# A change to a kernel

A Trainium2 kernel in raw Bass. Each change is traced through the code before it is run; then its result is given, and at the end why.

## The inputs

From the reference program:

~~~python
kernel_name = 'mk_vit_tower_d4_tok_img768_r4_4efa37'
~~~

The reference program's inputs, by name, type and shape:

~~~text
x: float32 [32, 3, 96, 96]
L0_tok_W: float32 [192, 768]
L0_tok_b: float32 [192]
L0_attn_pos_conv_w: float32 [192, 12, 128]
L0_attn_pos_conv_b: float32 [192]
L0_attn_ln0_g: float32 [192]
L0_attn_ln0_b: float32 [192]
L0_attn_Wq: float32 [12, 192, 192]
L0_attn_bq: float32 [12, 192]
L0_attn_Wk: float32 [12, 192, 192]
L0_attn_bk: float32 [12, 192]
L0_attn_Wv: float32 [12, 192, 192]
L0_attn_bv: float32 [12, 192]
L0_attn_Wo: float32 [12, 192, 192]
L0_attn_bo: float32 [12, 192]
L0_attn_ln1_g: float32 [12, 192]
L0_attn_ln1_b: float32 [12, 192]
L0_attn_W1: float32 [12, 192, 768]
L0_attn_b1: float32 [12, 768]
L0_attn_W2: float32 [12, 768, 192]
L0_attn_b2: float32 [12, 192]
L0_attn_ln2_g: float32 [12, 192]
L0_attn_ln2_b: float32 [12, 192]
L0_ffn_attn_q: float32 [4, 192, 768]
L0_ffn_attn_k: float32 [4, 192, 768]
L0_ffn_attn_v: float32 [4, 192, 768]
L0_ffn_attn_o: float32 [4, 768, 192]
L0_ffn_ffn_wi: float32 [4, 192, 768]
L0_ffn_ffn_wo: float32 [4, 768, 192]
L0_ffn_ln1: float32 [4, 192]
L0_ffn_ln2: float32 [4, 192]
L0_ffn_ln_f: float32 [192]
L0_ffn_rel_emb: float32 [32, 12]
L0_ffn_gate_w: float32 [2, 192, 8]
L0_ffn_moe_w1: float32 [2, 8, 192, 768]
L0_ffn_moe_w2: float32 [2, 8, 768, 192]
L1_attn_W_qkv: float32 [2304, 192]
L1_attn_W_out: float32 [192, 768]
L1_ffn_router_w: float32 [8, 192]
L1_ffn_router_b: float32 [8]
L1_ffn_expert_w: float32 [8, 192, 192]
L1_ffn_expert_b: float32 [8, 192]
L2_attn_W_attn: float32 [576, 192]
L2_attn_W_out: float32 [192, 192]
L2_attn_lambda_q1: float32 [8]
L2_attn_lambda_k1: float32 [8]
L2_attn_lambda_q2: float32 [8]
L2_attn_lambda_k2: float32 [8]
L2_ffn_gate_w: float32 [192, 8]
L2_ffn_gate_b: float32 [8]
L2_ffn_w1: float32 [8, 192, 768]
L2_ffn_b1: float32 [8, 768]
L2_ffn_w2: float32 [8, 768, 192]
L2_ffn_b2: float32 [8, 192]
L3_attn_W_qkv: float32 [192, 576]
L3_attn_b_qkv: float32 [576]
L3_ffn_router_w: float32 [16, 192]
L3_ffn_router_b: float32 [16]
L3_ffn_corr_bias: float32 [16]
L3_ffn_gWg: float32 [16, 192, 96]
L3_ffn_gbg: float32 [16, 96]
L3_ffn_gWu: float32 [16, 192, 96]
L3_ffn_gbu: float32 [16, 96]
L3_ffn_gWd: float32 [16, 96, 192]
L3_ffn_gbd: float32 [16, 192]
L3_ffn_sWg: float32 [192, 192]
L3_ffn_sbg: float32 [192]
L3_ffn_sWu: float32 [192, 192]
L3_ffn_sbu: float32 [192]
L3_ffn_sWd: float32 [192, 192]
L3_ffn_sbd: float32 [192]
~~~

## The kernel

This version passes the check below. Parts that the changes do not touch are left out, as marked.

~~~python
from contextlib import ExitStack, contextmanager
import numpy as np
import concourse.bass as bass
from concourse import mybir
F32 = mybir.dt.float32
I32 = mybir.dt.int32
ALU = mybir.AluOpType
ACT = mybir.ActivationFunctionType
AX = mybir.AxisListType
IMAGES, SIDE, PATCH, CHANNELS = 32, 96, 16, 3
LEN = (SIDE // PATCH) ** 2
GROUP = 3
TILE = GROUP * LEN
# ... lines 14 to 16 left out
DIM, FF = 192, 768
HALF = DIM // 2
BLOCKS = [[0, 1, 2, 3], [4, 5, 6, 7], [8, 9, 10]]
BLOCK_TILES = 4
FCH = FF // 128
# ... lines 22 to 24 left out
CONV_GROUPS, CONV_CH, CONV_K = 16, 12, 128
CONV_J = 9
CONV_BLOCKS = LEN // CONV_J
CONV_D = 2 * CONV_BLOCKS - 1
# ... lines 29 to 38 left out
class Loop:
    def __init__(self, sem, per, lead=0):
        self.sem, self.per, self.lead = sem, per, lead
    def at(self, turn, k):
        assert 1 - self.lead <= k <= self.per, (self.sem.name, k, self.per)
        return turn * self.per + (self.lead + k)
class Own:
    def __init__(self, sem):
        self.sem, self.n = sem, 0
# ... lines 48 to 56 left out
    for _ in range(3):
# ... lines 58 to 64 left out
def norm_stats(dve, own, S, tiles, src):
    for g in tiles:
        dve.bn_stats(S.stats[:, g, :], src[:, g, :]).then_inc(own.sem, own.up())
# ... lines 68 to 70 left out
def norm_scale(dve, own, S, tiles, eps, root=False):
# ... lines 72 to 83 left out
def norm_apply(dve, own, S, tiles, src, dst, done, gain=None, shift=None, root=False):
# ... lines 85 to 100 left out
    for g in tiles:
        signal(dve.scalar_tensor_tensor(dst[:, g, :], dst[:, g, :], S.rstd[:, g:g + 1], shift,
                                        ALU.mult, ALU.add))
def normalise(dve, own, S, tiles, src, dst, eps, gain=None, shift=None, root=False, done=None):
    norm_stats(dve, own, S, tiles, src)
    norm_scale(dve, own, S, tiles, eps, root)
# ... lines 107 to 113 stand in the diff
        self.scale = scale
        self.in_unit = 2 * per_bank
        self.units = chunks * in_chunk // self.in_unit
        self.width = per_bank * TILE
        self.outs = out_chunks // self.units
# ... lines 119 to 125 stand in the diff
        pe.wait_ge(ready.sem, ready.at(turn, g + 1))
        if g >= 2:
            pe.wait_ge(out.sem, out.at(turn, g - 1))
        for c in range(2):
            ins = pe.transpose(S.ps[0:HALF, 4 + g % 2, c * TILE:(c + 1) * TILE],
                               src[:, g, c * HALF:(c + 1) * HALF], S.ident[0:TILE, 0:TILE])
        ins.then_inc(done.sem, 1)
def act_transposed(act, S, A, turn, blk, done, out):
    for g in BLOCKS[blk]:
        act.wait_ge(done.sem, done.at(turn, g + 1))
        act.activation(S.xt[:, :, g * TILE:(g + 1) * TILE],
                       S.ps[0:HALF, 4 + g % 2, 0:2 * TILE].rearrange("p (c t) -> p c t", c=2),
                       ACT.Copy).then_inc(out.sem, 1)
def pe_queries_keys(pe, S, A, turn, blk, c):
    hd, tiles = A.heads, BLOCKS[blk]
    c0, cols = tiles[0] * TILE, len(tiles) * TILE
    if c == 0:
        pe.wait_ge(A.w_qkv.sem, A.w_qkv.at(turn, A.w_qkv.per))
        pe.wait_ge(A.xt_out.sem, A.xt_out.at(turn, tiles[-1] + 1))
# ... lines 145 to 150 stand in the diff
        for kc in range(2):
            ins = pe.matmul(S.ps[0:hd.rows, (2 * c + keys) % 4, 0:cols], w[:, kc, c * hd.rows:(c + 1) * hd.rows],
                            S.xt[:, kc, c0:c0 + cols], start=kc == 0, stop=kc == 1)
        ins.then_inc(A.pe_qk.sem, 1)
def pe_values(pe, S, A, turn, blk, emptied):
    hd, tiles = A.heads, BLOCKS[blk]
    n = tiles[0] * hd.v_tiles
    wide = hd.v_heads * hd.v_width // hd.v_tiles
    if blk:
        pe.wait_ge(A.o_out.sem, A.o_out.at(turn, tiles[0] * hd.units))
    else:
        free, at_turn, count = emptied
        pe.wait_ge(free.sem, free.at(at_turn, count))
    for g in tiles:
        for vt in range(hd.v_tiles):
            if n >= tiles[0] * hd.v_tiles + 2:
                pe.wait_ge(A.v_out.sem, A.v_out.at(turn, n - 1))
# ... lines 168 to 170 left out
            ins.then_inc(A.pe_v.sem, 1)
            n += 1
def pe_attend(pe, S, A, turn, blk, src):
    hd, tiles = A.heads, BLOCKS[blk]
    base, count = tiles[0] * hd.units, len(tiles) * hd.units
# ... lines 176 to 181 stand in the diff
                pe_project(pe, S, A, turn, blk - 1)
            else:
                for b in (1, 2):
                    pe_transpose(pe, S, A, turn, b, src, A.x_ready, A.pe_xt, A.xt_out)
        if s < count:
            n, lg, u = base + s, s // hd.units, s % hd.units
# ... lines 188 to 205 left out
        if s >= 3:
            r = s - 3
            lg, u = r // hd.units, r % hd.units
            pe.wait_ge(A.pt_out.sem, A.pt_out.at(turn, base + r + 1))
            if r == 0:
                pe.wait_ge(A.v_out.sem, A.v_out.at(turn, (tiles[-1] + 1) * hd.v_tiles))
                if blk:
                    pe.wait_ge(A.y_read.sem, A.y_read.at(turn, tiles[0]))
# ... lines 214 to 223 stand in the diff
def pe_attention(pe, S, A, turn, src, emptied):
    hd = A.heads
    pe_transpose(pe, S, A, turn, 0, src, A.x_ready, A.pe_xt, A.xt_out)
    for b in range(3):
        for c in range(2 if b else 0, hd.chunks):
# ... lines 229 to 232 left out
def pe_project(pe, S, A, turn, blk):
    hd, tiles = A.heads, BLOCKS[blk]
    pe.wait_ge(A.w_o.sem, A.w_o.at(turn, A.w_o.per))
    pe.wait_ge(A.o_out.sem, A.o_out.at(turn, (tiles[-1] + 1) * hd.units))
    if blk < 2:
        pe.wait_ge(A.v_out.sem, A.v_out.at(turn, (BLOCKS[blk + 1][-1] + 1) * hd.v_tiles))
    for lg, g in enumerate(tiles):
        if lg >= 2:
            pe.wait_ge(A.y_read.sem, A.y_read.at(turn, g - 1))
        for c in range(hd.out_chunks):
# ... lines 243 to 262 stand in the diff
def act_attend(act, S, A, turn, blk):
    hd, tiles = A.heads, BLOCKS[blk]
    base, count = tiles[0] * hd.units, len(tiles) * hd.units
    for s in range(count + 2):
        if s < count:
            act.wait_ge(A.s_max.sem, A.s_max.at(turn, base + s + 1))
            for h in range(hd.in_unit):
# ... lines 270 to 273 left out
        if s >= 2:
            r = s - 2
            act.wait_ge(A.pe_pt.sem, A.pe_pt.at(turn, base + r + 1))
            act.activation(S.pt[:, r % 2, 0:2 * hd.width].rearrange("p (b n) -> p b n", b=2),
                           S.ps[0:TILE, 4:6, 0:hd.width], ACT.Copy).then_inc(A.pt_out.sem, 1)
        if blk == 0 and s == 1:
# ... lines 280 to 312 stand in the diff
    wide = 2 * hd.width
    for s in range(count + 3):
        if s < count:
# ... lines 316 to 324 left out
            dve.tensor_reduce(S.nmax[:, s % 4, 0:hd.in_unit], p.rearrange("p (h t) -> p h t", t=TILE), AX.X, ALU.max,
                              negate=True).then_inc(A.s_max.sem, 1)
        if blk and s == 1:
            add(BLOCKS[blk - 1][:2])
        if s >= 3:
# ... lines 330 to 338 stand in the diff
            dve.reciprocal(S.recs[:, r % 4, 0:hd.in_unit], S.sums[:, r % 4, 0:hd.in_unit]).then_inc(own.sem, own.up())
            dve.wait_ge(own.sem, own.n)
            p = S.p[:, r % 4, 0:wide].rearrange("p (h t) -> p h t", t=TILE)
            dve.tensor_tensor(p, p, S.recs[:, r % 4, 0:hd.in_unit].unsqueeze(2).to_broadcast([TILE, hd.in_unit, TILE]),
# ... lines 343 to 347 left out
        if blk < 2 and count <= s < count + 2:
            dve_keys(dve, S, A, turn, blk + 1, s - count)
def dve_attention(dve, own, S, A, turn, add, norm):
# ... lines 351 to 358 stand in the diff
        for part in range(3):
            norm(BLOCKS[2], part)
def pe_hidden(pe, S, F, turn, blk, load_turn=None):
    tiles = BLOCKS[blk]
    c0, cols = tiles[0] * TILE, len(tiles) * TILE
    load_turn = turn if load_turn is None else load_turn
    pe.wait_ge(F.w_1.sem, F.w_1.at(load_turn, F.w_1.per))
# ... lines 366 to 372 left out
def pe_outputs(pe, S, F, turn, blk, emptied, load_turn=None):
    tiles = BLOCKS[blk]
    load_turn = turn if load_turn is None else load_turn
    pe.wait_ge(F.w_2.sem, F.w_2.at(load_turn, F.w_2.per))
    if blk == 0:
        free, at_turn, count = emptied
        pe.wait_ge(free.sem, free.at(at_turn, count))
    for lg, g in enumerate(tiles):
# ... lines 381 to 388 left out
def pe_ff(pe, S, F, turn, blk, emptied, load_turn=None):
# ... lines 390 to 405 left out
def act_ff(act, S, F, turn, blk, func):
    cols = len(BLOCKS[blk]) * TILE
    for m in range(FCH):
        act.wait_ge(F.pe_h.sem, F.pe_h.at(turn, blk * FCH + m + 1))
        bias = F.b1[:, m:m + 1] if F.b1 is not None else 0.0
        act.activation(S.h1[:, m, 0:cols], S.ps[:, m % 4, 0:cols], func, bias=bias).then_inc(F.h_out.sem, 1)
# ... lines 412 to 417 left out
def dve_top_mask(dve, own, S, R, mask, scores, E, K, n=TILES):
# ... lines 419 to 433 left out
def dve_route(dve, own, S, R, turn, E, K, bias=None, whole=True, eps=0.0):
    dve.wait_ge(R.logits_done.sem, R.logits_done.at(turn, 1))
    lg, ex, cw, mask, col = R.logits, R.ex, R.cw, R.mask, R.col
    src = S.ps[0:TILE, 4, 0:TILES * E].rearrange("p (g e) -> p g e", e=E)
    if bias is None:
        dve.tensor_copy(lg, src).then_inc(own.sem, own.up())
    else:
        dve.tensor_tensor(lg, src, bias.unsqueeze(1).to_broadcast([TILE, TILES, E]), ALU.add).then_inc(own.sem, own.up())
# ... lines 442 to 444 left out
    dve.tensor_reduce(col, lg, AX.X, ALU.max).then_inc(own.sem, own.up())
    dve.wait_ge(own.sem, own.n)
    dve.tensor_tensor(ex, lg, wide(col), ALU.subtract).then_inc(R.shifted.sem, 1)
# ... lines 448 to 471 left out
def router_buffers(nc, ctx, sem, prefix, E, per=1):
    R = Names()
    def sb(name, shape):
        return ctx.enter_context(nc.sbuf_tensor(prefix + name, shape, F32))
    R.gt, R.eq = sb("gt", [TILE, TILES * E * E])[:, :], sb("eq", [TILE, TILES * E * E])[:, :]
    R.before = sb("before", [TILE, E, E])
    R.logits, R.ex, R.cw, R.mask = (sb(n, [TILE, TILES, E])[:, :, :] for n in ("logits_sb", "ex", "cw", "top"))
    R.col = sb("col", [TILE, TILES])[:, :]
    R.logits_done, R.shifted, R.exped = (
        Loop(sem(prefix + n), per) for n in ("logits_done", "shifted", "exped"))
# ... lines 482 to 488 left out
def experts(nc, ctx, sem, prefix, biased):
    def sb(name, shape):
        return ctx.enter_context(nc.sbuf_tensor(prefix + name, shape, F32))
    def loop(name, per, lead=0):
        return Loop(sem(prefix + name), per, lead)
    pe_h, h_out, pe_y = loop("hidden", 3 * FCH), loop("hidden_out", 3 * FCH), loop("ff_done", TILES)
    y_read = loop("ff_read", TILES, lead=TILES)
    both = []
# ... lines 497 to 504 left out
def sp_expert(sp, F, w1, w2, b1=None):
# ... lines 506 to 511 left out
def stage_small_attention(nc, S, IN, layers=12):
    A, F = Names(), Names()
    with ExitStack() as ctx:
        sem = ctx.enter_context(stage_semaphores(nc))
        def sb(name, shape):
            return ctx.enter_context(nc.sbuf_tensor("sa_" + name, shape, F32))
        def loop(name, per, lead=0):
            return Loop(sem("sa_" + name), per, lead)
        hd = A.heads = SMALL
# ... lines 521 to 530 stand in the diff
        F.b1 = sb("b1", [128, FCH])
        F.w2 = sb("w2", [128, FCH, DIM])
        ln2 = sb("ln2", [TILE, 3 * DIM])
        A.kb = sb("keys_apart", [hd.rows, hd.chunks, BLOCK_TILES, hd.in_chunk * TILE])
        plus = sb("x_plus_bias", [TILE, TILES, DIM])
        total = sb("sum", [TILE, TILES, DIM])
        A.mask = lambda u: S.mask[:, 0:2 * hd.width].rearrange("p (b n) -> p b n", b=2)
        units = TILES * hd.units
# ... lines 539 to 544 stand in the diff
        A.pe_y, A.y_read, F.x_ready = loop("projected", TILES), loop("projected_read", TILES), loop("x1_ready", TILES)
        F.pe_xt, F.xt_out = loop("x1_turned", TILES), loop("xt1_out", TILES)
# ... lines 547 to 560 stand in the diff
            def load_1(t):
                sp.dma_start(F.w1[:, :, :], IN["a_w1"][t]).then_inc(F.w_1.sem, 16)
# ... lines 563 to 567 left out
            with sp.Fori(0, layers - 1) as t:
                sp.wait_ge(A.pe_y.sem, A.pe_y.at(t, TILES))
                sp.wait_ge(plus_ready.sem, plus_ready.at(t, 3))
# ... lines 571 to 578 left out
        def _(pe):
            with pe.Fori(0, layers) as t:
                pe_attention(pe, S, A, t, S.x, (F.y_read, t, 0))
# ... lines 582 to 588 stand in the diff
        def _(pool):
# ... lines 590 to 600 stand in the diff
                    add(BLOCKS[b], ln2[:, 0:DIM], plus_ready)
        @block.vector
        def _(dve):
            own = Own(own_dve)
            dve.nop().then_inc(A.x_ready.sem, TILES)
            dve.nop().then_inc(F.y_read.sem, TILES)
            with dve.Fori(0, layers) as t:
                dve.wait_ge(A.w_qkv.sem, A.w_qkv.at(t, A.w_qkv.per))
                def add(tiles):
                    blk = tiles[0] // BLOCK_TILES
                    dve.wait_ge(plus_ready.sem, plus_ready.at(t, blk + 1))
                    for g in tiles:
                        dve.wait_ge(A.pe_y.sem, A.pe_y.at(t, g + 1))
                        dve.tensor_tensor(total[:, g, :], S.ps[0:TILE, 6 + g % 2, 0:DIM], plus[:, g, :],
                                          ALU.add).then_inc(A.y_read.sem, 1)
                def norm(tiles, part):
# ... lines 617 to 621 left out
                    else:
                        dve.wait_ge(A.w_o.sem, A.w_o.at(t, A.w_o.per))
                        norm_apply(dve, own, S, tiles, total, S.x, F.x_ready.sem, ln1[:, 0:DIM], ln1[:, DIM:2 * DIM])
                dve_attention(dve, own, S, A, t, add, norm)
                dve.wait_ge(F.w_2.sem, F.w_2.at(t, F.w_2.per))
                for b in range(3):
                    dve.wait_ge(plus_ready.sem, plus_ready.at(t, 3 + b + 1))
# ... lines 629 to 635 left out
                dve.sem_clear(own.sem)
                own.restart()
# ... lines 638 to 648 stand in the diff
    A.wo = ctx.enter_context(nc.sbuf_tensor(prefix + "wo", [hd.out_rows, hd.out_chunks, DIM], F32))
# ... lines 650 to 664 stand in the diff
        dve.wait_ge(P.pe_y.sem, P.pe_y.at(turn, g + 1))
        dve.tensor_tensor(into[:, g, :], S.ps[0:TILE, bank or 6 + g % 2, 0:DIM], into[:, g, :],
                          ALU.add).then_inc(P.y_read.sem, 1)
    dve.wait_ge(P.y_read.sem, P.y_read.at(turn, tiles[-1] + 1))
def stage_large_attention(nc, S, IN, pairs=2):
    E, K = 8, 2
    layers = 2 * pairs
# ... lines 672 to 678 stand in the diff
        def loop(name, per, lead=0):
            return Loop(sem("la_" + name), per, lead)
        F.w1, F.b1, F.w2 = sb("w1", [HALF, 2, FF]), None, sb("w2", [128, FCH, DIM])
        bias = sb("position_bias", [TILE, 12 * TILE])
        gains = sb("gains", [TILE, 2 * layers + 1, DIM])
        normed = sb("normed", [TILE, TILES, DIM])
        A.mask = lambda u: bias[:, u * 2 * hd.width:(u + 1) * 2 * hd.width].rearrange("p (b n) -> p b n", b=2)
# ... lines 686 to 689 left out
        R = router_buffers(nc, ctx, sem, "la_r_", E)
# ... lines 691 to 694 left out
        own_dve = sem("la_dve_own")
        block = ctx.enter_context(nc.Block())
        @block.sync
        def _(sp):
            def load_expert(m, e):
                sp_expert(sp, M[e % 2], IN["b_m1"][m, e], IN["b_m2"][m, e])
            sp.dma_start(A.w[:, :, :], IN["b_qkv"][0]).then_inc(A.w_qkv.sem, 16)
            sp.dma_start(gains[:, :, :], IN["b_gains"]).then_inc(consts.sem, 16)
            sp.dma_start(S.hmask[:, :], IN["hmask64"]).then_inc(consts.sem, 16)
            sp.dma_start(bias[:, :], IN["b_bias"]).then_inc(consts.sem, 16)
            sp.dma_start(R.before[:, :, :], IN["before8"]).then_inc(consts.sem, 16)
            sp.dma_start(A.wo[:, :, :], IN["b_wo"][0]).then_inc(A.w_o.sem, 16)
# ... lines 707 to 710 left out
            for t in range(layers):
                more = t + 1 < layers
                if more:
                    sp.wait_ge(A.v_out.sem, A.v_out.at(t, TILES * hd.v_tiles))
                    sp.dma_start(A.w[:, :, :], IN["b_qkv"][t + 1]).then_inc(A.w_qkv.sem, 16)
                    sp.wait_ge(F.x_ready.sem, F.x_ready.at(t, TILES))
                    sp.dma_start(A.wo[:, :, :], IN["b_wo"][t + 1]).then_inc(A.w_o.sem, 16)
# ... lines 718 to 749 left out
        def _(act):
            with act.Fori(0, pairs) as p:
                for odd in range(2):
                    t = 2 * p + odd
                    act_attention(act, S, A, t)
                    act_turned_ff(act, S, A, F, t, ACT.Relu)
                act_route(act, S, R, p)
                with act.Fori(0, E // 2) as q:
                    for k in range(2):
                        for b in range(3):
                            act_ff(act, S, M[k], p * E + 2 * q + k, b, ACT.Gelu)
# ... lines 761 to 774 left out
                    def add(tiles):
                        dve_add_output(dve, S, A, t, S.x, tiles)
# ... lines 777 to 805 left out
            dve.wait_ge(own.sem, own.n)
SHARP = Heads(128, 6, 2, 2, 64, 6, 128, 12, 64, 2, 8.0)
# ... lines 808 to 814 stand in the diff
        block = ctx.enter_context(nc.Block())
        @block.sync
        def _(sp):
            sp.dma_start(A.w[:, :, :], IN[prefix + "qkv"]).then_inc(A.w_qkv.sem, 16)
            sp.dma_start(S.hmask[:, :], IN["hmask64"]).then_inc(small, 16)
            sp.dma_start(A.wo[:, :, :], IN[prefix + "wo"]).then_inc(A.w_o.sem, 16)
        @block.tensor
        def _(pe):
            pe_attention(pe, S, A, 0, S.x, (A.x_ready, 0, TILES))
        @block.scalar
        def _(act):
            act_attention(act, S, A, 0)
        @block.vector
        def _(dve):
            own = Own(own_dve)
            for b in range(3):
                normalise(dve, own, S, BLOCKS[b], S.h, S.x, 1e-5, done=A.x_ready.sem)
            dve.wait_ge(small, 16)
            def add(tiles):
                dve_add_output(dve, S, A, 0, S.h, tiles)
            dve_attention(dve, own, S, A, 0, add, None)
def stage_difference_attention(nc, S, IN, prefix="d_"):
# ... lines 837 to 839 left out
    with ExitStack() as ctx:
        sem = ctx.enter_context(stage_semaphores(nc))
        A = Names()
        def sb(name, shape):
            return ctx.enter_context(nc.sbuf_tensor(prefix + name, shape, F32))
        def loop(name, per):
            return Loop(sem(prefix + name), per)
        w, wo = sb("qkv", [HALF, 2, 3 * DIM]), sb("wo", [HALF, 2, DIM])
# ... lines 848 to 852 left out
        both = sb("difference", [TILE, 2, PAIRS])
# ... lines 854 to 856 left out
        A.x_ready, A.pe_xt, A.xt_out = loop("x_ready", TILES), loop("x_turned", TILES), loop("xt_out", TILES)
# ... lines 858 to 862 left out
        A.pe_y, A.y_read = loop("projected", TILES), loop("projected_read", TILES)
        own_dve = sem(prefix + "dve_own")
        block = ctx.enter_context(nc.Block())
        @block.sync
        def _(sp):
            sp.dma_start(w[:, :, :], IN[prefix + "qkv"]).then_inc(w_loaded.sem, 16)
            sp.dma_start(wo[:, :, :], IN[prefix + "wo"]).then_inc(w_loaded.sem, 16)
            sp.dma_start(lam[:, :, :], IN[prefix + "lambda"]).then_inc(small.sem, 16)
# ... lines 871 to 923 left out
        def _(pool):
            for g in range(TILES):
                pool.wait_ge(diff.sem, diff.at(0, g + 1))
                if g >= 2:
                    pool.wait_ge(y_ready.sem, y_ready.at(0, g - 1))
                weights = both[:, g % 2, :].rearrange("p (q k) -> p q k", k=NH).unsqueeze(2).to_broadcast([TILE, NH, 2 * HD, NH])
                values = qkv[:, g % 2, 2 * DIM:].rearrange("p (k d) -> p d k", d=2 * HD).unsqueeze(1).to_broadcast(
                    [TILE, NH, 2 * HD, NH])
                pool.tensor_tensor(vprod[:, g % 2, :, :].rearrange("p (q d) k -> p q d k", d=2 * HD), weights, values,
                                   ALU.mult).then_inc(vprods.sem, 1)
# ... lines 934 to 988 left out
class Mixture:
    def __init__(self, nc, ctx, sem, prefix, E, outputs, bias_width=None):
        def sb(name, shape):
            return ctx.enter_context(nc.sbuf_tensor(prefix + name, shape, F32))
        def loop(name, per, lead=0):
            return Loop(sem(prefix + name), per, lead)
        self.E, self.outputs = E, outputs
        self.R = router_buffers(nc, ctx, sem, prefix + "r_", E)
# ... lines 997 to 1040 left out
def stage_two_layer_experts(nc, S, IN, prefix="f_"):
    E, K = 8, 2
    with ExitStack() as ctx:
        sem = ctx.enter_context(stage_semaphores(nc))
# ... lines 1045 to 1047 left out
        block = ctx.enter_context(nc.Block())
        @block.sync
        def _(sp):
            X.sp_small(sp, IN, prefix, "before8")
            for e in range(2):
                sp_expert(sp, M[e], IN[prefix + "w1"][e], IN[prefix + "w2"][e], IN[prefix + "b1"][e])
            with sp.Fori(0, E // 2 - 1) as q:
                for k in range(2):
                    sp.wait_ge(F.y_read.sem, F.y_read.at(2 * q + k, TILES))
                    e = 2 * q + 2 + k
                    sp_expert(sp, M[k], IN[prefix + "w1"][e], IN[prefix + "w2"][e], IN[prefix + "b1"][e])
        @block.tensor
        def _(pe):
            X.pe_start(pe, S)
            X.pe_bias(pe, S)
            pe.wait_ge(X.y_read.sem, X.y_read.at(0, TILES))
            with pe.Fori(0, E // 2) as q:
                for k in range(2):
                    for b in range(3):
                        pe_ff(pe, S, M[k], 2 * q + k, b, (F.y_read, 2 * q + k, 0), load_turn=q)
        @block.scalar
        def _(act):
            X.act_start(act, S)
            act_route(act, S, X.R, 0)
            X.act_bias(act, S)
            with act.Fori(0, E // 2) as q:
                for k in range(2):
                    act.wait_ge(M[k].w_1.sem, M[k].w_1.at(q, 32))
                    for b in range(3):
                        act_ff(act, S, M[k], 2 * q + k, b, ACT.Gelu)
# ... lines 1078 to 1092 left out
def stage_linear_experts(nc, S, IN, prefix="e_"):
    E, K = 8, 2
    with ExitStack() as ctx:
        sem = ctx.enter_context(stage_semaphores(nc))
# ... lines 1097 to 1102 left out
        block = ctx.enter_context(nc.Block())
        @block.sync
        def _(sp):
            X.sp_small(sp, IN, prefix, "before8")
            sp.dma_start(w[:, :, :, :], IN[prefix + "w"]).then_inc(loaded, 16)
        @block.tensor
        def _(pe):
            X.pe_start(pe, S)
            X.pe_bias(pe, S)
            pe.wait_ge(X.y_read.sem, X.y_read.at(0, TILES))
            pe.wait_ge(loaded, 16)
            with pe.Fori(0, E) as e:
                for g in range(TILES):
                    if g != 1:
                        pe.wait_ge(Y.y_read.sem, Y.y_read.at(e, max(g - 1, 0)))
                    for kc in range(2):
                        ins = pe.matmul(S.ps[0:TILE, 6 + g % 2, 0:DIM], S.xt[:, kc, g * TILE:(g + 1) * TILE],
                                        w[:, kc, e, :], start=kc == 0, stop=kc == 1)
                    ins.then_inc(Y.pe_y.sem, 1)
        @block.scalar
        def _(act):
            X.act_start(act, S)
            act_route(act, S, X.R, 0)
            X.act_bias(act, S)
        @block.vector
        def _(dve):
            own = Own(X.own_sem)
            dve.nop().then_inc(Y.y_read.sem, TILES)
            for b in range(3):
                normalise(dve, own, S, BLOCKS[b], S.h, S.x, 1e-5, done=X.x_ready.sem)
            dve.wait_ge(X.small.sem, X.small.at(0, 64))
            X.R.cw = X.cw[:, :, 0:E]
            dve_route(dve, own, S, X.R, 0, E, K, bias=X.router_bias[:, :], eps=1e-9)
            dve.nop().then_inc(X.cw_ready.sem, 1)
            dve_add_output(dve, S, X, 0, S.h, range(TILES))
            with dve.Fori(0, E) as e:
                dve_add_scaled(dve, S, Y, e, S.h, lambda g: X.cw[:, g, bass.ds(e, 1)], range(TILES))
            dve.wait_ge(Y.y_read.sem, Y.y_read.at(E - 1, TILES))
def allocate(nc, ctx):
    S = Names()
    def sb(name, shape, dt=F32):
        return ctx.enter_context(nc.sbuf_tensor(name, shape, dt))
    S.h = sb("residual", [TILE, TILES, DIM])
    S.x = sb("inner", [TILE, TILES, DIM])
    S.xt = sb("inner_T", [HALF, 2, TOKENS])
    S.ident = sb("identity", [128, 128])
    S.mask = sb("images_apart", [TILE, 6 * TILE])
    S.hmask = sb("head_mask", [128, 12])
    S.stats = sb("stats", [TILE, TILES, 6])
    S.meanvar = sb("meanvar", [TILE, TILES, 2])
    S.rstd = sb("rstd", [TILE, TILES])
    S.small = sb("small", [TILE, 2, TILES])
    S.smalli = sb("smalli", [TILE, TILES], I32)
    S.qt = sb("queries_T", [128, FCH, BLOCK_TILES * TILE])
    S.v = sb("values", [TILE, BLOCK_TILES, FF])
    S.ot = sb("heads_T", [128, FCH, BLOCK_TILES * TILE])
    S.h1 = sb("hidden_T", [128, FCH, BLOCK_TILES * TILE])
    S.p = sb("probs", [TILE, 4, 6 * TILE])
    S.pt = sb("probs_T", [TILE, 2, 6 * TILE])
    S.nmax = sb("nmax", [TILE, 4, 6])
    S.sums = sb("sums", [TILE, 4, 6])
    S.recs = sb("recs", [TILE, 4, 6])
    S.ps = ctx.enter_context(nc.psum_tensor("ps", [128, 8, BANK], F32))
    return S
def stage_start(nc, S, IN):
# ... lines 1168 to 1184 stand in the diff
        sem = ctx.enter_context(stage_semaphores(nc))
        A = Names()
        def sb(name, shape):
            return ctx.enter_context(nc.sbuf_tensor("t_" + name, shape, F32))
        def loop(name, per):
            return Loop(sem("t_" + name), per)
        patches = (S.qt, S.ot, S.h1)
        w, bias, ln0 = sb("w", [128, FCH, DIM]), sb("bias", [TILE, DIM]), sb("ln0", [TILE, 2 * DIM])
# ... lines 1193 to 1201 left out
        A.pe_y, A.y_read = loop("embedded", TILES), loop("embedded_read", TILES)
# ... lines 1203 to 1205 left out
        own_dve = sem("t_dve_own")
        block = ctx.enter_context(nc.Block())
        def groups(t, q):
            rows = t.rearrange("(g c) (j n) -> g (c j) n", c=CONV_CH, j=CONV_J)
# ... lines 1210 to 1213 left out
        def _(sp):
            sp.dma_start(w[:, :, :], IN["t_w"]).then_inc(w_loaded.sem, 16)
            sp.dma_start(bias[:, :], IN["t_bias"]).then_inc(w_loaded.sem, 16)
# ... lines 1217 to 1304 left out
def stage_decay_attention(nc, S, IN, prefix="h_"):
    with ExitStack() as ctx:
        sem = ctx.enter_context(stage_semaphores(nc))
        A = Names()
        def sb(name, shape):
            return ctx.enter_context(nc.sbuf_tensor(prefix + name, shape, F32))
        def loop(name, per):
            return Loop(sem(prefix + name), per)
        w, qkb, vb, decay = sb("qkv", [HALF, 2, 3 * DIM]), sb("qk_bias", [HALF, 4]), sb("v_bias", [TILE, DIM]), sb("decay", [TILE, TILE])
        st = sb("scores_T", [TILE, 2, TILE])
        loaded = loop("loaded", 64)
        A.x_ready, A.pe_xt, A.xt_out = loop("x_ready", TILES), loop("x_turned", TILES), loop("xt_out", TILES)
        qk_done, qk_out, v_done, v_out = loop("qk_done", 12), loop("qk_out", 12), loop("v_done", TILES), loop("v_out", TILES)
        s_done, s_out = loop("scores_done", TILES), loop("scores_out", TILES)
        A.pe_y, A.y_read = loop("out_done", TILES), loop("out_read", TILES)
        own_dve = sem(prefix + "dve_own")
        block = ctx.enter_context(nc.Block())
        @block.sync
        def _(sp):
            for dst, name in ((w[:, :, :], "qkv"), (qkb[:, :], "qk_bias"), (vb[:, :], "v_bias"), (decay[:, :], "decay")):
                sp.dma_start(dst, IN[prefix + name]).then_inc(loaded.sem, 16)
        @block.tensor
        def _(pe):
# ... lines 1328 to 1331 left out
            for b, tiles in enumerate(BLOCKS):
                c0, cols = tiles[0] * TILE, len(tiles) * TILE
# ... lines 1334 to 1366 left out
        def _(act):
            for b in range(3):
                act_transposed(act, S, A, 0, b, A.pe_xt, A.xt_out)
            act.wait_ge(loaded.sem, loaded.at(0, 64))
            for b, tiles in enumerate(BLOCKS):
                for m in range(4):
                    act.wait_ge(qk_done.sem, qk_done.at(0, 4 * b + m + 1))
                    act.activation(S.qt[0:HALF, m, 0:len(tiles) * TILE], S.ps[0:HALF, m, 0:len(tiles) * TILE],
                                   ACT.Identity, bias=qkb[:, m:m + 1]).then_inc(qk_out.sem, 1)
# ... lines 1376 to 1393 left out
def stage_gated_experts(nc, S, IN, prefix="i_"):
    E, G, GROUPS, K, ALL = 16, 4, 2, 4, 18
    STEPS = 6
    with ExitStack() as ctx:
        sem = ctx.enter_context(stage_semaphores(nc))
        X = Mixture(nc, ctx, sem, prefix, E, ALL, bias_width=2 * E)
        R = X.R
        def sb(name, shape):
            return ctx.enter_context(nc.sbuf_tensor(prefix + name, shape, F32))
        def loop(name, per, lead=0):
            return Loop(sem(prefix + name), per, lead)
# ... lines 1405 to 1412 left out
        block = ctx.enter_context(nc.Block())
# ... lines 1414 to 1417 left out
        def _(sp):
            X.sp_small(sp, IN, prefix, "before16")
            for k in range(2):
                sp.dma_start(w[k][:, :], IN[prefix + "w"][k]).then_inc(w_loaded[k].sem, 16)
            with sp.Fori(0, ALL // 2 - 1) as q:
                for k in range(2):
                    sp.wait_ge(pe_y.sem, pe_y.at(q, (k + 1) * TILES))
                    sp.dma_start(w[k][:, :], IN[prefix + "w"][2 * q + 2 + k]).then_inc(w_loaded[k].sem, 16)
        @block.tensor
        def _(pe):
# ... lines 1428 to 1430 left out
            with pe.Fori(0, ALL // 2) as q:
                for s in range(STEPS + 1):
                    if s < STEPS:
                        k, tiles = s // 3, BLOCKS[s % 3]
                        c0, cols = tiles[0] * TILE, len(tiles) * TILE
# ... lines 1436 to 1453 left out
        def _(act):
            X.act_start(act, S)
            act.wait_ge(R.shifted.sem, R.shifted.at(0, 1))
            act.activation(R.ex, R.ex, ACT.Sigmoid).then_inc(R.exped.sem, 1)
            X.act_bias(act, S)
            with act.Fori(0, ALL // 2) as q:
                for s in range(STEPS):
                    k, cols = s // 3, len(BLOCKS[s % 3]) * TILE
                    act.wait_ge(gu_done.sem, gu_done.at(q, s + 1))
                    act.activation(silu[:, s % 2, 0:cols], S.ps[0:HALF, 2 * (s % 2), 0:cols], ACT.Silu,
                                   bias=w[k][:, 3 * DIM:3 * DIM + 1]).then_inc(silu_out.sem, 1)
        @block.vector
        def _(dve):
# ... lines 1467 to 1473 left out
            bias = X.router_bias
# ... lines 1475 to 1491 left out
       [TILE, TILES * G, E // G]), ALU.mult).then_inc(own.sem, own.up())
# ... lines 1493 to 1508 left out
            with dve.Fori(0, ALL // 2) as q:
                for s in range(STEPS + 1):
                    if s < STEPS:
                        k, cols = s // 3, len(BLOCKS[s % 3]) * TILE
# ... lines 1513 to 1529 left out
        sem = ctx.enter_context(stage_semaphores(nc))
        stored = sem("stored")
        block = ctx.enter_context(nc.Block())
        @block.sync
        def _(sp):
            whole = TILES - 1
            sp.dma_start(out[0:whole * GROUP].rearrange("(g b) l d -> (b l) g d", b=GROUP),
                         S.h[:, 0:whole, :]).then_inc(stored, 16)
            left = IMAGES - whole * GROUP
            sp.dma_start(out[whole * GROUP:IMAGES].rearrange("b l d -> (b l) d"), S.h[0:left * LEN, whole, :]).then_inc(stored, 16)
            sp.wait_ge(stored, 32)
# ... lines 1541 to 1544 left out
        S = allocate(nc, ctx)
# ... lines 1546 to 1559 left out
def rows_of(w, rows):
    *lead, k, n = w.shape
    return np.ascontiguousarray(np.moveaxis(w.reshape(*lead, k // rows, rows, n), -3, -2))
def spread(v):
    return np.broadcast_to(v[..., None, :], (*v.shape[:-1], TILE, v.shape[-1])).copy()
def lay_out(i):
# ... lines 1566 to 1571 left out
    rows = np.arange(128)
    o["hmask16"] = (rows[:, None] // 16 == np.arange(12)[None, :]).astype(f)
    o["hmask64"] = (rows[:, None] // 64 == np.arange(12)[None, :]).astype(f)
# ... lines 1575 to 1585 stand in the diff
    o["a_w2"] = rows_of(a["W2"], 128)
    o["a_ln2"] = np.concatenate([spread(a[k]) for k in ("b2", "ln2_g", "ln2_b")], -1)
    b = {k[7:]: v for k, v in i.items() if k.startswith("L0_ffn_")}
    o["b_qkv"] = np.concatenate([rows_of(b[k], HALF) for k in ("attn_q", "attn_k", "attn_v")], -1)
    o["b_wo"] = rows_of(b["attn_o"], 128)
    o["b_w1"], o["b_w2"] = rows_of(b["ffn_wi"], HALF), rows_of(b["ffn_wo"], 128)
# ... lines 1592 to 1645 left out
    apart = np.arange(CONV_D) - (CONV_BLOCKS - 1)
# ... lines 1647 to 1663 left out
~~~

## The check

Each version is built for the chip and then run in the instruction-level simulator with its race detector on. The run must end, and the outputs must be finite and agree with the reference within bounds. A version can fail by a data race, a semaphore race, a deadlock, NaN or inf, wrong values, a read of memory that it has not written, or a refusal by the build. The simulator fills memory that was never written with NaN and refuses most reads of bytes that still belong to an earlier tile.

## Change 1, to the kernel above

~~~diff
--- before.py
+++ after.py
@@ -107,7 +107,8 @@
     norm_apply(dve, own, S, tiles, src, dst, done, gain, shift, root)
 class Heads:
     def __init__(self, rows, chunks, in_chunk, per_bank, slot, out_chunks, out_rows, v_heads, v_width, v_tiles,
-                 scale):
+                 scale, shared=False):
+        self.shared = shared
         self.rows, self.chunks, self.in_chunk, self.per_bank = rows, chunks, in_chunk, per_bank
         self.slot, self.out_chunks, self.out_rows = slot, out_chunks, out_rows
         self.v_heads, self.v_width, self.v_tiles = v_heads, v_width, v_tiles
@@ -119,7 +120,8 @@
     def bank(self, unit, i):
         first = unit * self.in_unit + i * self.per_bank
         return first // self.in_chunk, first % self.in_chunk * TILE
-SMALL = Heads(96, 2, 6, 3, 32, 4, 96, 12, 16, 1, 16 ** -0.5)
+SPREAD = HALF + 16
+SMALL = Heads(96, 2, 6, 3, SPREAD, 2, 96, 12, 16, 1, 16 ** -0.5, shared=True)
 LARGE = Heads(128, 6, 2, 2, 64, 6, 128, 12, 64, 2, 1.0)
 def pe_transpose(pe, S, A, turn, blk, src, ready, done, out):
     for g in BLOCKS[blk]:
@@ -145,6 +147,7 @@
     if c >= 2:
         pe.wait_ge(A.q_out.sem, A.q_out.at(turn, blk * hd.chunks + c - 1))
         pe.wait_ge(A.k_out.sem, A.k_out.at(turn, blk * hd.chunks + c - 1))
+        pe.wait_ge(A.k_spread.sem, A.k_spread.at(turn, blk * hd.chunks + c - 1))
     elif blk:
         pe.wait_ge(A.s_read.sem, A.s_read.at(turn, tiles[0] * hd.units - 1 + c))
     for keys, w in enumerate((A.wq, A.wk)):
@@ -176,6 +179,7 @@
     pb, w = hd.per_bank, hd.width
     pe.wait_ge(A.q_out.sem, A.q_out.at(turn, (blk + 1) * hd.chunks))
     pe.wait_ge(A.k_out.sem, A.k_out.at(turn, (blk + 1) * hd.chunks))
+    pe.wait_ge(A.k_spread.sem, A.k_spread.at(turn, (blk + 1) * hd.chunks))
     for s in range(count + 3):
         if s == 2:
             if blk:
@@ -214,10 +218,15 @@
             if r >= 2:
                 pe.wait_ge(A.o_out.sem, A.o_out.at(turn, base + r - 1))
             for h in range(2 * pb):
-                vh, j, i = u * 2 * pb + h, h % pb, h // pb
-                ins = pe.matmul(S.ps[j * hd.slot:(j + 1) * hd.slot, 6 + r % 2, i * TILE:(i + 1) * TILE],
-                                S.v[:, lg, vh * hd.slot:(vh + 1) * hd.slot], S.pt[:, r % 2, h * TILE:(h + 1) * TILE],
-                                start=True, stop=True)
+                turned = S.pt[:, r % 2, h * TILE:(h + 1) * TILE]
+                if hd.shared:
+                    v0 = u * SPREAD * hd.in_unit + h * hd.rows
+                    ins = pe.matmul(S.ps[0:hd.rows, 6 + r % 2, 0:TILE], A.v[:, lg, v0:v0 + hd.rows], turned,
+                                    start=h == 0, stop=h == 2 * pb - 1)
+                else:
+                    vh, j, i = u * 2 * pb + h, h % pb, h // pb
+                    ins = pe.matmul(S.ps[j * hd.slot:(j + 1) * hd.slot, 6 + r % 2, i * TILE:(i + 1) * TILE],
+                                    A.v[:, lg, vh * hd.slot:(vh + 1) * hd.slot], turned, start=True, stop=True)
             ins.then_inc(A.pe_o.sem, 1)
         if blk < 2 and count <= s < count + 2:
             pe_queries_keys(pe, S, A, turn, blk + 1, s - count)
@@ -243,20 +252,28 @@
             ins = pe.matmul(S.ps[0:TILE, 6 + lg % 2, 0:DIM], S.ot[0:hd.out_rows, c, lg * TILE:(lg + 1) * TILE],
                             A.wo[:, c, :], start=c == 0, stop=c == hd.out_chunks - 1)
         ins.then_inc(A.pe_y.sem, 1)
-def act_queries(act, S, A, turn, blk, c):
+def act_queries_keys(act, S, A, turn, blk, c):
     hd, cols = A.heads, len(BLOCKS[blk]) * TILE
     act.wait_ge(A.pe_qk.sem, A.pe_qk.at(turn, (blk * hd.chunks + c) * 2 + 1))
     src, dst = S.ps[0:hd.rows, 2 * c % 4, 0:cols], S.qt[0:hd.rows, c, 0:cols]
     ins = act.activation(dst, src, ACT.Identity, bias=A.bq[:, c:c + 1]) if A.biased else \
         act.activation(dst, src, ACT.Copy)
     ins.then_inc(A.q_out.sem, 1)
+    act.wait_ge(A.pe_qk.sem, A.pe_qk.at(turn, (blk * hd.chunks + c) * 2 + 2))
+    src = S.ps[0:hd.rows, (2 * c + 1) % 4, 0:cols].rearrange("p (g t) -> p g t", t=TILE)
+    for j in range(hd.in_chunk // 2):
+        dst = A.kb[:, c, 0:len(BLOCKS[blk]), j * TILE:(j + 1) * TILE]
+        head = S.hmask[0:hd.rows, j:j + 1]
+        ins = act.activation(dst, src, ACT.Identity, scale=head, bias=A.bk_spread[:, c * 6 + j:c * 6 + j + 1]) \
+            if A.biased else act.activation(dst, src, ACT.Copy, scale=head)
+    ins.then_inc(A.k_spread.sem, 1)
 def act_values(act, S, A, turn, blk):
     hd, tiles = A.heads, BLOCKS[blk]
     heads = hd.v_heads // hd.v_tiles
     for n in range(tiles[0] * hd.v_tiles, (tiles[-1] + 1) * hd.v_tiles):
         act.wait_ge(A.pe_v.sem, A.pe_v.at(turn, n + 1))
         lg, vt = n // hd.v_tiles - tiles[0], n % hd.v_tiles
-        slots = S.v[:, lg, 0:hd.v_heads * hd.slot].rearrange("p (h d) -> p h d", d=hd.slot)
+        slots = A.v[:, lg, 0:hd.v_heads * hd.slot].rearrange("p (h d) -> p h d", d=hd.slot)
         act.activation(slots[:, vt * heads:(vt + 1) * heads, 0:hd.v_width],
                        S.ps[0:TILE, 6 + n % 2, 0:heads * hd.v_width].rearrange("p (h d) -> p h d", h=heads),
                        ACT.Copy).then_inc(A.v_out.sem, 1)
@@ -280,33 +297,25 @@
             for b in (1, 2):
                 act_transposed(act, S, A, turn, b, A.pe_xt, A.xt_out)
         if blk < 2 and s >= count:
-            act_queries(act, S, A, turn, blk + 1, s - count)
+            act_queries_keys(act, S, A, turn, blk + 1, s - count)
 def act_attention(act, S, A, turn):
     act_transposed(act, S, A, turn, 0, A.pe_xt, A.xt_out)
     for b in range(3):
         for c in range(2 if b else 0, A.heads.chunks):
-            act_queries(act, S, A, turn, b, c)
-        if not A.biased:
-            act_values(act, S, A, turn, b)
+            act_queries_keys(act, S, A, turn, b, c)
+        act_values(act, S, A, turn, b)
         act_attend(act, S, A, turn, b)
 def dve_keys(dve, S, A, turn, blk, c):
     hd, tiles = A.heads, BLOCKS[blk]
     dve.wait_ge(A.pe_qk.sem, A.pe_qk.at(turn, (blk * hd.chunks + c) * 2 + 2))
     src = S.ps[0:hd.rows, (2 * c + 1) % 4, 0:len(tiles) * TILE].rearrange("p (g t) -> p g t", t=TILE)
-    for j in range(hd.in_chunk):
+    for j in range(hd.in_chunk // 2, hd.in_chunk):
         dst = A.kb[:, c, 0:len(tiles), j * TILE:(j + 1) * TILE]
         if A.biased:
             ins = dve.tensor_scalar(dst, src, A.bk[:, c:c + 1], S.hmask[0:hd.rows, j:j + 1], ALU.add, ALU.mult)
         else:
             ins = dve.tensor_scalar(dst, src, S.hmask[0:hd.rows, j:j + 1], None, ALU.mult)
     ins.then_inc(A.k_out.sem, 1)
-def dve_values(dve, S, A, turn, blk):
-    hd = A.heads
-    for lg, g in enumerate(BLOCKS[blk]):
-        dve.wait_ge(A.pe_v.sem, A.pe_v.at(turn, g + 1))
-        dst = S.v[:, lg, 0:hd.v_heads * hd.slot].rearrange("p (h d) -> p h d", d=hd.slot)[:, :, 0:hd.v_width]
-        dve.tensor_tensor(dst, S.ps[0:TILE, 6 + g % 2, 0:DIM].rearrange("p (h d) -> p h d", d=hd.v_width),
-                          A.bv.rearrange("p (h d) -> p h d", d=hd.v_width), ALU.add).then_inc(A.v_out.sem, 1)
 def dve_attend(dve, own, S, A, turn, blk, add, norm):
     hd, tiles = A.heads, BLOCKS[blk]
     base, count = tiles[0] * hd.units, len(tiles) * hd.units
@@ -330,9 +339,11 @@
             r = s - 3
             lg, u = r // hd.units, r % hd.units
             dve.wait_ge(A.pe_o.sem, A.pe_o.at(turn, base + r + 1))
-            dve.tensor_copy(S.ot[0:hd.out_rows, u * hd.outs:(u + 1) * hd.outs, lg * TILE:(lg + 1) * TILE],
-                            S.ps[0:hd.out_rows, 6 + r % 2, 0:hd.outs * TILE].rearrange("p (c t) -> p c t", t=TILE)
-                            ).then_inc(A.o_out.sem, 1)
+            dst = S.ot[0:hd.out_rows, u * hd.outs:(u + 1) * hd.outs, lg * TILE:(lg + 1) * TILE]
+            src = S.ps[0:hd.out_rows, 6 + r % 2, 0:hd.outs * TILE].rearrange("p (c t) -> p c t", t=TILE)
+            ins = dve.tensor_scalar(dst, src, A.bv[:, u:u + 1], None, ALU.add) if A.biased else \
+                dve.tensor_copy(dst, src)
+            ins.then_inc(A.o_out.sem, 1)
         if 1 <= s <= count:
             r = s - 1
             dve.wait_ge(A.p_exp.sem, A.p_exp.at(turn, base + r + 1))
@@ -351,8 +362,6 @@
     for b in range(3):
         for c in range(2 if b else 0, A.heads.chunks):
             dve_keys(dve, S, A, turn, b, c)
-        if A.biased:
-            dve_values(dve, S, A, turn, b)
         dve_attend(dve, own, S, A, turn, b, add, norm)
     add(BLOCKS[2])
     if norm is not None:
@@ -521,10 +530,10 @@
         A.biased = True
         gate = sb("qkv", [HALF, 2, 3 * DIM])
         A.wq, A.wk, A.wv = gate[:, :, 0:DIM], gate[:, :, DIM:2 * DIM], gate[:, :, 2 * DIM:3 * DIM]
-        qkb = sb("qk_bias", [HALF, 4])
-        A.bq, A.bk = qkb[:, 0:2], qkb[:, 2:4]
-        vo_bias = sb("vo_bias", [TILE, 2 * DIM])
-        A.bv = vo_bias[:, 0:DIM]
+        qkvb = sb("qkv_bias", [HALF, 18])
+        A.bq, A.bk, A.bv, A.bk_spread = qkvb[:, 0:2], qkvb[:, 2:4], qkvb[:, 4:6], qkvb[:, 6:18]
+        o_bias = sb("o_bias", [TILE, DIM])
+        A.v = sb("values_apart", [TILE, BLOCK_TILES, 12 * SPREAD])
         A.wo = sb("wo", [hd.out_rows, hd.out_chunks, DIM])
         ln1 = sb("ln1", [TILE, 2 * DIM])
         F.w1 = sb("w1", [HALF, 2, FF])
@@ -539,6 +548,7 @@
         A.w_qkv, A.w_o, F.w_1, F.w_2 = loop("qkv_loaded", 48), loop("wo_loaded", 32), loop("w1_loaded", 32), loop("w2_loaded", 32)
         A.x_ready, A.pe_xt, A.xt_out = loop("x_ready", TILES), loop("x_turned", TILES), loop("xt_out", TILES)
         A.pe_qk, A.q_out, A.k_out = loop("qk_done", 6 * hd.chunks), loop("q_out", 3 * hd.chunks), loop("k_out", 3 * hd.chunks)
+        A.k_spread = loop("k_spread", 3 * hd.chunks)
         A.pe_v, A.v_out = loop("v_done", TILES), loop("v_out", TILES)
         A.pe_s, A.s_read, A.s_max, A.p_exp = (loop(n, units) for n in ("scores", "scores_read", "max", "exp"))
         A.p_norm, A.pe_pt, A.pt_out, A.pe_o, A.o_out = (loop(n, units) for n in ("probs", "probs_turned", "pt_out", "heads_done", "o_out"))
@@ -547,14 +557,14 @@
         F.pe_h, F.h_out = loop("hidden", 3 * FCH), loop("hidden_out", 3 * FCH)
         F.pe_y, F.y_read = loop("ff_done", TILES), loop("ff_read", TILES, TILES)
         plus_ready = loop("plus_ready", 6)
-        own_dve = sem("sa_dve_own")
+        own_dve, zeroed = sem("sa_dve_own"), sem("sa_values_zeroed")
         block = ctx.enter_context(nc.Block())
         @block.sync
         def _(sp):
             def load_qkv(t):
                 sp.dma_start(gate[:, :, :], IN["a_qkv"][t]).then_inc(A.w_qkv.sem, 16)
-                sp.dma_start(qkb[:, :], IN["a_qkb"][t]).then_inc(A.w_qkv.sem, 16)
-                sp.dma_start(vo_bias[:, :], IN["a_vob"][t]).then_inc(A.w_qkv.sem, 16)
+                sp.dma_start(qkvb[:, :], IN["a_qkvb"][t]).then_inc(A.w_qkv.sem, 16)
+                sp.dma_start(o_bias[:, :], IN["a_ob"][t]).then_inc(A.w_qkv.sem, 16)
             def load_o(t):
                 sp.dma_start(A.wo[:, :, :], IN["a_wo"][t]).then_inc(A.w_o.sem, 16)
                 sp.dma_start(ln1[:, :], IN["a_ln1"][t]).then_inc(A.w_o.sem, 16)
@@ -582,7 +592,9 @@
                 pe_turned_ff(pe, S, A, F, t, S.x)
         @block.scalar
         def _(act):
+            act.wait_ge(zeroed, 1)
             with act.Fori(0, layers) as t:
+                act.wait_ge(A.w_qkv.sem, A.w_qkv.at(t, A.w_qkv.per))
                 act_attention(act, S, A, t)
                 act_turned_ff(act, S, A, F, t, ACT.Gelu)
         @block.gpsimd
@@ -590,11 +602,12 @@
             def add(tiles, bias, done):
                 pool.tensor_tensor(plus[:, tiles[0]:tiles[-1] + 1, :], S.x[:, tiles[0]:tiles[-1] + 1, :],
                                    bias.unsqueeze(1).to_broadcast([TILE, len(tiles), DIM]), ALU.add).then_inc(plus_ready.sem, 1)
+            pool.memset(A.v[:, :, :], 0.0).then_inc(zeroed, 1)
             with pool.Fori(0, layers) as t:
                 pool.wait_ge(A.w_qkv.sem, A.w_qkv.at(t, A.w_qkv.per))
                 for b in range(3):
                     pool.wait_ge(A.x_ready.sem, A.x_ready.at(t, BLOCKS[b][-1] + 1))
-                    add(BLOCKS[b], vo_bias[:, DIM:2 * DIM], plus_ready)
+                    add(BLOCKS[b], o_bias[:, :], plus_ready)
                 pool.wait_ge(F.w_2.sem, F.w_2.at(t, F.w_2.per))
                 for b in range(3):
                     pool.wait_ge(F.x_ready.sem, F.x_ready.at(t, BLOCKS[b][-1] + 1))
@@ -638,11 +651,11 @@
             dve.wait_ge(A.x_ready.sem, A.x_ready.at(layers, TILES))
             dve.tensor_tensor(S.h[:, :, :], S.h[:, :, :], S.x[:, :, :], ALU.add).then_inc(own.sem, own.up())
             dve.wait_ge(own.sem, own.n)
-def attention_buffers(nc, ctx, sem, prefix, hd, parts_w, parts_o):
+def attention_buffers(nc, ctx, sem, prefix, hd, S):
     A = Names()
     def loop(name, per, lead=0):
         return Loop(sem(prefix + name), per, lead)
-    A.heads, A.biased = hd, False
+    A.heads, A.biased, A.v = hd, False, S.v
     wide = hd.chunks * hd.rows
     w = A.w = ctx.enter_context(nc.sbuf_tensor(prefix + "qkv", [HALF, 2, 2 * wide + hd.v_heads * hd.v_width], F32))
     A.wq, A.wk, A.wv = w[:, :, 0:wide], w[:, :, wide:2 * wide], w[:, :, 2 * wide:]
@@ -650,15 +663,15 @@
     A.kb = ctx.enter_context(nc.sbuf_tensor(
         prefix + "keys_apart", [hd.rows, hd.chunks, BLOCK_TILES, hd.in_chunk * TILE], F32))
     units = TILES * hd.units
-    A.w_qkv, A.w_o = loop("qkv_loaded", 16 * parts_w), loop("wo_loaded", 16 * parts_o)
+    A.w_qkv, A.w_o = loop("qkv_loaded", 16), loop("wo_loaded", 16)
     A.x_ready, A.pe_xt, A.xt_out = loop("x_ready", TILES), loop("x_turned", TILES), loop("xt_out", TILES)
     A.pe_qk, A.q_out, A.k_out = loop("qk_done", 6 * hd.chunks), loop("q_out", 3 * hd.chunks), loop("k_out", 3 * hd.chunks)
+    A.k_spread = loop("k_spread", 3 * hd.chunks)
     A.pe_v, A.v_out = loop("v_done", TILES * hd.v_tiles), loop("v_out", TILES * hd.v_tiles)
     A.pe_s, A.s_read, A.s_max, A.p_exp = (loop(n, units) for n in ("scores", "scores_read", "max", "exp"))
     A.p_norm, A.pe_pt, A.pt_out, A.pe_o, A.o_out = (
         loop(n, units) for n in ("probs", "probs_turned", "pt_out", "heads_done", "o_out"))
     A.pe_y, A.y_read = loop("projected", TILES), loop("projected_read", TILES)
-    A.pe_banks_free = lambda pe, turn: None
     return A
 def dve_add_output(dve, S, P, turn, into, tiles, bank=None):
     for g in tiles:
@@ -672,7 +685,7 @@
     with ExitStack() as ctx:
         sem = ctx.enter_context(stage_semaphores(nc))
         hd = LARGE
-        A = attention_buffers(nc, ctx, sem, "la_", hd, 1, 1)
+        A = attention_buffers(nc, ctx, sem, "la_", hd, S)
         F = Names()
         def sb(name, shape):
             return ctx.enter_context(nc.sbuf_tensor("la_" + name, shape, F32))
@@ -808,7 +821,7 @@
 def stage_sharp_attention(nc, S, IN, prefix="g_", hd=SHARP):
     with ExitStack() as ctx:
         sem = ctx.enter_context(stage_semaphores(nc))
-        A = attention_buffers(nc, ctx, sem, prefix, hd, 1, 1)
+        A = attention_buffers(nc, ctx, sem, prefix, hd, S)
         A.mask = lambda u: S.mask[:, 0:2 * hd.width].rearrange("p (b n) -> p b n", b=2)
         small = sem(prefix + "constants_loaded")
         own_dve = sem(prefix + "dve_own")
@@ -1168,17 +1181,12 @@
     with ExitStack() as ctx:
         sem = ctx.enter_context(stage_semaphores(nc))
         loaded = sem("constants_loaded")
-        zeroed = sem("values_zeroed")
         block = ctx.enter_context(nc.Block())
         @block.sync
         def _(sp):
             for dst, name in ((S.ident, "ident"), (S.mask, "image_mask"), (S.hmask, "hmask16")):
                 sp.dma_start(dst[:, :], IN[name]).then_inc(loaded, 16)
             sp.wait_ge(loaded, 48)
-        @block.gpsimd
-        def _(pool):
-            pool.memset(S.v[:, :, :], 0.0).then_inc(zeroed, 1)
-            pool.wait_ge(zeroed, 1)
 def stage_patches_and_convolution(nc, S, IN, scratch_in, scratch_out):
     GT = CONV_BLOCKS * PADDED
     with ExitStack() as ctx:
@@ -1575,11 +1583,13 @@
     a = {k[8:]: v for k, v in i.items() if k.startswith("L0_attn_")}
     nl = a["Wq"].shape[0]
     o["a_qkv"] = np.concatenate([rows_of(a[k], HALF) for k in ("Wq", "Wk", "Wv")], -1)
-    o["a_qkb"] = np.concatenate([a[k].reshape(nl, 2, HALF).transpose(0, 2, 1) for k in ("bq", "bk")], -1)
-    o["a_vob"] = np.concatenate([spread(a["bv"]), spread(a["bo"])], -1)
-    wo = np.zeros((nl, 12, 32, DIM), f)
-    wo[:, :, :16] = a["Wo"].reshape(nl, 12, 16, DIM)
-    o["a_wo"] = rows_of(wo.reshape(nl, 384, DIM), 96)
+    apart = np.zeros((nl, 6, 16, 2, 6), f)
+    for j in range(6):
+        apart[:, j, :, :, j] = a["bk"].reshape(nl, 2, 6, 16)[:, :, j].transpose(0, 2, 1)
+    o["a_qkvb"] = np.concatenate([a[k].reshape(nl, 2, HALF).transpose(0, 2, 1) for k in ("bq", "bk", "bv")]
+                                 + [apart.reshape(nl, HALF, 12)], -1)
+    o["a_ob"] = spread(a["bo"])
+    o["a_wo"] = rows_of(a["Wo"], HALF)
     o["a_ln1"] = np.concatenate([spread(a["ln1_g"]), spread(a["ln1_b"])], -1)
     o["a_w1"] = rows_of(a["W1"], HALF)
     o["a_b1"] = a["b1"].reshape(nl, FCH, 128).transpose(0, 2, 1)
~~~

### Trace

1. The hunks, in order.
 - `Heads` gains `shared`.
 - `SMALL` takes slot `SPREAD` = 96 + 16 = 112 and 2 output chunks.
 - `pe_queries_keys` and `pe_attend` wait on a new `A.k_spread`.
 - The PV matmul gets a shared form that accumulates into `S.ps[0:96, 6 + r % 2, 0:TILE]` from `A.v`.
 - `act_queries` becomes `act_queries_keys`. It also reads key bank (2c+1)%4 and writes half of `A.kb`, with `S.hmask` as scale and `A.bk_spread` as bias.
 - `act_values` writes `A.v` and is now used in the biased case too. `dve_values` goes.
 - `dve_keys` keeps the upper half of j.
 - The DVE evacuation of heads adds `A.bv`.
 - The small stage gets new tensors `qkvb`, `o_bias`, `A.v`, a `k_spread` loop, a `zeroed` semaphore with its memset, and ACT waits on `zeroed` and `w_qkv`.
 - `attention_buffers` takes `S` and gets `k_spread`.
 - `stage_start` loses the `S.v` memset. `lay_out` gets new arrays.

2. Shared PV indexing. For SMALL, `in_unit` = 2·3 = 6, `units` = 2·6/6 = 2 and `outs` = 2/2 = 1. Head h of unit u lies at columns 672u + 112h to +16. Its matmul reads from v0 = 672u + 96h, 96 columns wide, so the head falls on output rows 16h to 16h+15. For h = 0 that is rows 0-15. For h = 3 the window is 288-383 and the head 336-351, hence rows 48-63. For h = 5 the window is 480-575 and the head 560-575, hence rows 80-95. Neighbouring heads at ±112 fall outside each window: for h = 5 the previous head ends at 464, below 480. The last column is 672+576 = 1248, below 1344. `start=h == 0, stop=h == 2 * pb - 1` makes one group of six. The values agree.

3. Do the gaps in `A.v` hold NaN? `pool.memset(A.v[:, :, :], 0.0).then_inc(zeroed, 1)` fills them, and `act.wait_ge(zeroed, 1)` precedes every ACT write. PE reads `A.v` only after `v_out`, which ACT increments. The chain is complete. `S.v` is no longer zeroed, but for LARGE `v_width` = slot = 64 and 12·64 = 768, so ACT writes every column that is read.

4. Biases. `apart[:, j, :, :, j]` has shape (nl, 16, 2), and the transposed `bk` slice is (nl, 16, 2). Row 16j+d, column 6c+j then matches `A.bk_spread[:, c * 6 + j]`. With scale `head` equal to 1 on those rows and 0 elsewhere, in·head + spread bias equals (k+b)·mask. `A.bv[:, u:u+1]` is added after probabilities that sum to 1, so it stands in for a bias on V. `a_wo` by 96 rows gives two chunks, matching `out_chunks` = 2. The parts of `a_qkvb` make 2+2+2+12 = 18 columns. Nothing is wrong in value here.

5. Space in the small stage: the shared tensors come to about 89.3 KB per partition and the stage's printed ones to about 80.7 KB (`A.v` 21504, `keys_apart` 20736, `plus` and `sum` 8448 each). That is near 170,000 of roughly 212,992 bytes, so it has room.

6. Could PE wait for ever on `k_spread`? `act_queries_keys` runs at c = 0..chunks-1 for block 0, and at s ≥ count plus c ≥ 2 for later blocks, once per chunk. PE asks for c-1 before chunk c, which frees the bank used by c-2. `per` is 3·chunks. The counts match, and no cycle appears.

7. Key bank. Both engines now wait for the same count. ACT has `act.wait_ge(A.pe_qk.sem, A.pe_qk.at(turn, (blk * hd.chunks + c) * 2 + 2))` and reads `S.ps[0:hd.rows, (2 * c + 1) % 4, 0:cols]`. DVE has `dve.wait_ge(A.pe_qk.sem, ... * 2 + 2)` and reads the same bank. At turn 0, block 0, c = 0, both are released when `pe_qk` reaches 2. ACT runs j = 0..2 and DVE j = 3..5, each on bank 1, partitions 0-95. Is anything between them? `k_out` and `k_spread` are waited on by PE only; neither engine waits for the other. So two engines read one bank in the same quadrants with no order. The Trainium skill's PSUM page says such pairs collide, a ScalarE read against a VectorE read included, and that the readers then get wrong data. This stands from the first layer of the small stage, and again with c = 1 on bank 3. Their writes to `A.kb` take disjoint columns and do not clash.

8. The new ACT read of `S.hmask`: who orders it? In the small stage, `hmask16` was awaited by `sp.wait_ge(loaded, 48)` in an earlier block. In the sharp stage, SP writes `S.hmask` with `.then_inc(small, 16)`, and only DVE waits, with `dve.wait_ge(small, 16)`. That wait comes after the three `normalise` calls that raise `x_ready`. The ACT body is only `act_attention(act, S, A, 0)`. Its chain for c = 0 is `pe_qk`, from PE's waits on `w_qkv` and `xt_out`, from `x_ready`. None of these carries `small`. `k_out` is waited on only from c = 2, so chunks 0 and 1 read the mask unordered against the DMA that writes it. Different DMAs to `w_qkv` and `small` are not ordered by their queue either. This is a plain write/read data race. In the large stage ACT likewise has no wait on `consts`; the DVE lines that might order it through `x_ready` are left out.

9. Reload of `qkvb`: DVE reads `A.bv` late, at each head evacuation. SP waits for `pe_y.at(t, TILES)` at the top of its loop, and PE's projection waits on all `o_out`. That closes it as far as the printed lines go.

10. Weighing. Indexing, values, zero fill and semaphore counts hold. Two unordered accesses remain. One is the shared key bank read by ACT and DVE, met first, in the small stage's first chunk. The other, independent of how read-read pairs on a bank are judged, is ACT reading `S.hmask` in the sharp stage while its DMA may still be in flight. Both belong to the same class, so a data race is forecast.

Verdict before the run: it fails with a data race (chance of passing: 4 in 100).

### Result

The version failed with a data race.

~~~text
PsumBankConflict: PSUM bank conflict (core 0): Activation READ(ps) and the earlier DVE READ(ps) both use PSUM bank 1, partitions 0-31, and nothing orders them: the earlier instruction is DVE instruction #175 and engine Activation is only synchronized with DVE instructions through #172.
Prior Instruction I-2325 : DVE TensorScalarPtr out=[dt.float32@sa_keys_apart_set+540:[[5184, 96], [648, 4], [1, 108]]] in=[dt.float32@ps_set+512:[[4096, 96], [1, 432]], dt.float32@sa_qkv_bias_set+2:[[18, 96], [1, 1]], dt.float32@head_mask_set+5:[[12, 96], [1, 1]]] op0=AluOpType.add reverse0=False op1=AluOpType.mult reverse1=False apply_transpose=False is_tensor_scalar_addr=False is_scalar_tensor_tensor=False is_tensor_tensor_scan=False negate_second_output=False  update:S[sa_k_out]++1
Current Instruction I-1819 : ACT Activation wait:S[sa_qk_done]>=R[Activation_tmp_1816] out=[dt.float32@sa_keys_apart_set:[[5184, 96], [648, 4], [1, 108]]] in=[dt.float32@ps_set+512:[[4096, 96], [1, 432]], dt.float32@sa_qkv_bias_set+6:[[18, 96], [1, 1]], dt.float32@head_mask_set:[[12, 96], [1, 1]], 0] func=ActivationFunctionType.Identity 
~~~

## Trying a fix

Step 7 found this fault. Activation `I-1819` and DVE `I-2325` (#175) are its key reads of bank 1, partitions 0-31; Activation was synchronized only through #172. Activation must wait for `k_out`; this order also covers the unordered `S.hmask` read in step 8.

~~~diff
--- before.py
+++ after.py
@@ -261,4 +261,5 @@
     ins.then_inc(A.q_out.sem, 1)
     act.wait_ge(A.pe_qk.sem, A.pe_qk.at(turn, (blk * hd.chunks + c) * 2 + 2))
+    act.wait_ge(A.k_out.sem, A.k_out.at(turn, blk * hd.chunks + c + 1))
     src = S.ps[0:hd.rows, (2 * c + 1) % 4, 0:cols].rearrange("p (g t) -> p g t", t=TILE)
     for j in range(hd.in_chunk // 2):
~~~

The wait puts each ACT key read after the last DVE read of that chunk, and after DVE's `dve.wait_ge(small, 16)` in the sharp stage. The largest count is `3 * chunks`, equal to `per`. A cycle is the new risk, but at step `count` ACT raises `pt_out` before this wait, and DVE raises `p_norm` before its keys. Likely the left-out large-stage lines wait for `consts` too. Remaining doubt is a hidden fault elsewhere. Chance of passing: 85 in 100.

The patched version passed the check.

The run confirms that one ACT wait for `k_out` leaves no reported race or deadlock; the patched version was not run on a chip. It cures the fault. It gives up the overlap of the two key halves: ACT starts its half after DVE's. The mask order in the sharp stage follows from the code, but no run tested it alone. That DVE raises `p_norm` before its keys rests on left-out lines, as does the large stage's `consts` wait.

## Why change 1 failed

Different engines may not access one PSUM bank × quadrant at the same time, reads against reads included; the rule is on the Trainium skill's PSUM page. Before the change only DVE read the key chunk out of its bank. A run on the chip would suffer if the reads overlap: the page reports `PSUM_COLLISION` and mostly wrong data for colliding readers.

The trace in hindsight. The forecast was right, and step 7 decided it. Steps 2 and 4 hold where recounted: the last column is 1248 of 1344, and the bias columns number 18.

The failing run does not settle step 8, the sharp stage's ACT read of `S.hmask`, because it stopped in the small stage. The patched version lacks that race: `k_out` follows `dve.wait_ge(small, 16)`, so the new ACT wait orders the mask read as well. Step 8's remark on the large stage and step 9's reload rest partly on left-out lines.

To carry over. When work on one PSUM bank is split between ScalarE and VectorE, check that one engine's access is ordered after the other's, by a direct wait or through a third engine: a shared wait on the matmul orders neither after the other, and even two reads of one bank × quadrant conflict when nothing orders them.
